# A change to a kernel

A Trainium2 kernel in raw Bass. Each change is traced through the code before it is run; then its result is given, and at the end why.

## The inputs

From the reference program:

~~~python
kernel_name = 'mk_gnn_resnorm_d4_gnn_r8_24d7ff'
~~~

The reference program's inputs, by name, type and shape:

~~~text
x: float32 [512, 512]
src: int32 [16384]
dst: int32 [16384]
edge_attr_4: float32 [16384, 4]
edge_attr_8: float32 [16384, 8]
L0_gnn_W: float32 [8, 64, 512]
L0_gnn_a: float32 [8, 128]
L1_gnn_Wq: float32 [512, 2048]
L1_gnn_bq: float32 [2048]
L1_gnn_Wk: float32 [512, 2048]
L1_gnn_bk: float32 [2048]
L1_gnn_Wv: float32 [512, 2048]
L1_gnn_bv: float32 [2048]
L1_gnn_Wskip: float32 [512, 2048]
L1_gnn_bskip: float32 [2048]
L1_gnn_Wlin: float32 [2048, 512]
L1_gnn_blin: float32 [512]
L1_gnn_gamma: float32 [512]
L1_gnn_beta: float32 [512]
L2_gnn_W_up0: float32 [128, 128]
L2_gnn_W_up1: float32 [128, 128]
L2_gnn_W_mlp1: float32 [8, 64]
L2_gnn_W_mlp2: float32 [64, 64]
L2_gnn_W_mlp3: float32 [64, 64]
L2_gnn_W_mlp4: float32 [64, 512]
L2_gnn_W_out0: float32 [256, 128]
L2_gnn_W_out1: float32 [256, 128]
L3_gnn_W1: float32 [512, 1024]
L3_gnn_att_src1: float32 [4, 256]
L3_gnn_att_dst1: float32 [4, 256]
L3_gnn_b1: float32 [1024]
L3_gnn_W2: float32 [1024, 1024]
L3_gnn_att_src2: float32 [4, 256]
L3_gnn_att_dst2: float32 [4, 256]
L3_gnn_b2: float32 [1024]
L3_gnn_fcW: float32 [1024, 512]
L3_gnn_fcb: float32 [512]
~~~

## The kernel

This version passes the check below. Parts that the changes do not touch are left out, as marked.

~~~python
from contextlib import ExitStack
import concourse.bass as bass
from concourse import mybir
F32 = mybir.dt.float32
F32R = mybir.dt.float32r
BF16 = mybir.dt.bfloat16
F16 = mybir.dt.float16
I32 = mybir.dt.int32
U32 = mybir.dt.uint32
ALU = mybir.AluOpType
ACT = mybir.ActivationFunctionType
AX = mybir.AxisListType
P = 128
N = 512
D = 512
E = 16384
NB = N // P
KB = D // P
ET = E // P
UNIT = 4 * P
NU = E // UNIT + NB - 1
REC = 16
NEG = -1.0e30
# ... lines 24 to 28 left out
MUL = 128
HID = 64
SILU_2MOM = 1.679177
SPLIT_PASSES = ((0, 0), (0, 1), (1, 0))
class Steps:
    def __init__(self, eng, sem, turn=0, per_turn=0):
        self.eng, self.sem, self.base, self.n, self.per_turn = eng, sem, turn * per_turn, 0, per_turn
    def link(self, instruction):
        self.mark(instruction)
        self.wait()
    def mark(self, instruction):
        instruction.then_inc(self.sem, 1)
        self.n += 1
    def wait(self):
        self.eng.wait_ge(self.sem, self.base + self.n)
    def done(self):
        assert self.n == self.per_turn, self.n
def graph_kernel(nc, x, src, dst, ea, ef, w0, a0, wq, bq, wk, bk, wv, bv, wskip, bskip, wlin, blin, gamma, beta,
# ... lines 47 to 49 left out
    with ctx:
        def sem(name):
            return ctx.enter_context(nc.semaphore(name))
        def sb(name, shape, dt=F32, where=ctx):
            return where.enter_context(nc.sbuf_tensor(name, shape, dt))
        ps = [ctx.enter_context(nc.psum_tensor(f"bank{b}", [P, 512], F32)) for b in range(8)]
        records = nc.dram_tensor("records", [(NU + 1) * UNIT, REC], F32)
        xup_dram = nc.dram_tensor("xup_dram", [N, 4 * MUL], F32)
        ident = sb("ident", [P, P])
        ones = sb("ones", [P, P])
        iota = sb("iota", [P, N])
# ... lines 61 to 69 left out
        s_stage = [sem(f"s_stage{b}") for b in range(2)]
        s_wh, s_split = sem("s_wh"), sem("s_split")
        s_b1 = sem("s_load_bias1")
        s_gate_dve, s_gate_pool, s_gate_sp = sem("s_gate_dve"), sem("s_gate_pool"), sem("s_gate_sp")
        def psum4(b):
            return ps[b][:, :].rearrange("p (c n) -> p c n", c=4)
        def layernorm(dve, s, s_var, s_std, src_t, dst_t):
            for c in range(NB):
                s.mark(dve.bn_stats(ln_stat[:, c, :], src_t[:, c, :]))
            s.wait()
            for c in range(NB):
                s.mark(dve.bn_aggr(ln_mv[:, c, :], ln_stat[:, c, :]))
            s.wait()
            dve.tensor_scalar(ln_std[:, :], ln_mv[:, :, 1], EPS, None, ALU.add).then_inc(s_var, 1)
# ... lines 84 to 88 left out
            s.wait()
# ... lines 90 to 93 left out
        wA, wB, wC = ([sb(f"w{n}{part}", [P, KB, D], F32R, lay1) for part in ("_hi", "_lo")] for n in "ABC")
# ... lines 95 to 108 left out
        def split_weights(pool, i, job):
            half, turn = job % 2, i * (3 - job % 2) + job // 2
            w = (wA, wB, wC, wA, wB)[job]
            pool.wait_ge(s_stage[half], turn * 16 + 16)
            pool.sem_inc(s_gate_pool, 1)
            pool.tensor_copy(w[0][:, :, :], stage[:, half, :, :]).then_inc(s_wh, 1)
            pool.wait_ge(s_wh, i * 5 + job + 1)
            pool.sem_inc(s_gate_pool, 1)
            pool.tensor_tensor(w[1][:, :, :], stage[:, half, :, :], w[0][:, :, :].bitcast(F32), ALU.subtract)\
                .then_inc(s_split, 1)
        with ExitStack() as c0:
# ... lines 120 to 160 left out
            s_idx, s_att, s_x, s_w0, s_a0, s_fill = (sem(n) for n in ("s_idx", "s_att", "s_x", "s_w0", "s_a0", "s_fill"))
            s_const, s_ident, s_iota, s_tot, s_off = (sem(n) for n in ("s_const", "s_ident", "s_iota", "s_tot", "s_off"))
            s_loc, s_pos, s_rec, s_cp = (sem(n) for n in ("s_loc", "s_pos", "s_rec", "s_cp"))
            s_sent = [sem(f"s_sent{b}") for b in range(2)]
            s_fillset, s_oh, s_ohfree, s_cnt, s_cs = (sem(n) for n in ("s_fillset", "s_oh", "s_ohfree", "s_cnt", "s_cs"))
            s_t0, s_t0c, s_xh, s_xhc, s_zero = (sem(n) for n in ("s_t0", "s_t0c", "s_xh", "s_xhc", "s_zero"))
            s_mT, s_mTc = sem("s_mT"), sem("s_mTc")
            s_v0, s_diag, s_sjb, s_ts, s_em, s_ex = (sem(n) for n in ("s_v0", "s_diag", "s_sjb", "s_ts", "s_em", "s_ex"))
            s_nm, s_xT, s_xTc, s_o, s_y, s_vl0 = (sem(n) for n in ("s_nm", "s_xT", "s_xTc", "s_o", "s_y", "s_vl0"))
            s_ln0, s_ln0r, s_lnx0, s_xT0, s_xT0c = (sem(n) for n in ("s_ln0", "s_ln0r", "s_lnx0", "s_xT0", "s_xT0c"))
            with nc.Block() as block:
# ... lines 172 to 195 left out
                def _(pool):
                    pool.iota(iota_i[:, :], pattern=[[1, N]], base=0, channel_multiplier=0).then_inc(s_iota, 1)
# ... lines 198 to 209 left out
                    pool.tensor_copy(rec[:, :, 12].bitcast(I32), src_i[:, :]).then_inc(s_rec, 1)
# ... lines 211 to 218 left out
                    def send(i, first):
                        for b in range(2):
                            if not first:
                                pool.wait_ge(s_sent[b], i * 64)
                            pool.tensor_copy(rbuf[:, b, :, :], rec[:, bass.ds(i * 8 + b * 4, 4), :]).then_inc(s_cp, 1)
                            pool.tensor_copy(ibuf[:, b, :], pos_i[:, bass.ds(i * 8 + b * 4, 4)]).then_inc(s_cp, 1)
                            pool.wait_ge(s_cp, i * 4 + b * 2 + 2)
                            pool.sem_inc(s_gate_pool, 1)
# ... lines 227 to 246 left out
                def _(pe):
# ... lines 248 to 272 left out
                    for c in range(NB):
                        pe.matmul(ps[4 + c][:, :], zero_b[:, 0:P], zero_b[:, :], start=True, stop=False,
                                  skip_group_check=True)
# ... lines 276 to 284 left out
                    for c in range(NB):
                        mm = pe.matmul(ps[4 + c][:, :], zero_b[:, 0:P], zero_b[:, :], start=False, stop=True,
                                       skip_group_check=True)
# ... lines 288 to 318 left out
                def _(act):
# ... lines 320 to 322 left out
                    for n in range(2 * KB):
                        act.wait_ge(s_t0, n + 1)
                        t = xT if n < KB else w0T
                        act.activation(t[:, n % KB, :], ps[n % 2][:, :], ACT.Copy).then_inc(s_t0c, 1)
                    for c in range(NB):
                        act.wait_ge(s_xh, c + 1)
                        act.activation(xh[:, c, :], ps[c % 2][:, :], ACT.Copy).then_inc(s_xhc, 1)
                    with act.Fori(0, H0) as h:
                        act.wait_ge(s_sjb, h + 1)
                        def tsum_step(c):
                            act.wait_ge(s_em, h * 4 + c + 1)
                            act.activation(tsum[:, c % 2, :], ps[0][:, :], ACT.Identity,
                                           bias=sij[:, 1, c, bass.ds(h, 1)]).then_inc(s_ts, 1)
# ... lines 336 to 339 left out
                        def evac_step(c):
                            act.wait_ge(s_xT, h * 4 + c + 1)
                            act.wait_ge(s_o, h * 4 + c + 1)
                            act.activation(exT[:, c % 2, :, :].rearrange("p g n -> p (g n)"), ps[2 + c % 2][:, :],
                                           ACT.Copy).then_inc(s_xTc, 1)
# ... lines 345 to 357 left out
                    for k in range(KB):
                        act.wait_ge(s_xT0, k + 1)
                        act.activation(xT[:, k, :], ps[k % 2][:, :], ACT.Copy).then_inc(s_xT0c, 1)
                @block.vector
                def _(dve):
# ... lines 363 to 378 left out
                    s.wait()
# ... lines 380 to 382 left out
                    s.wait()
# ... lines 384 to 395 left out
                    s.wait()
# ... lines 397 to 405 left out
                    with dve.Fori(0, ET // 4) as i:
                        for k in range(4):
# ... lines 408 to 410 left out
                            dve.tensor_scalar(ohs[:, k, :], iota_h[:, :], src_f[:, bass.ds(i * 4 + k, 1)], None,
                                              ALU.is_equal).then_inc(s_oh, 1)
                    dve.wait_ge(s_xhc, NB)
                    dve.wait_ge(s_a0, 32)
                    for c in range(NB):
                        for j in range(2):
                            s.mark(dve.tensor_tensor(prod[:, j, :], xh[:, c, :], a_b[:, j, :, :].rearrange("p h f -> p (h f)"), ALU.mult))
                        s.wait()
# ... lines 419 to 421 left out
                        s.wait()
# ... lines 423 to 425 left out
                    s.wait()
                    for c in range(NB):
                        ins = dve.tensor_scalar(nomask[:, c, :], count[:, c, :], 0.0, NEG, ALU.is_equal, ALU.mult)
                    ins.then_inc(s_cs, 1)
# ... lines 430 to 436 left out
                    with dve.Fori(0, H0) as h:
                        v = Steps(dve, s_vl0, h, 12)
                        dve.wait_ge(s_ts, h * 4 + 4)
                        dve.tensor_tensor(diag[:, :, :], ident[:, None, :].to_broadcast([P, NB, P]),
                                          sij[:, 0, :, bass.ds(h, 1)].to_broadcast([P, NB, P]), ALU.mult).then_inc(s_diag, 1)
                        def score(c):
                            dve.wait_ge(s_ts, h * 4 + c + 5)
                            dve.sem_inc(s_gate_dve, 1)
                            dve.tensor_tensor_reduce(esc[:, c % 2, :], tsum[:, c % 2, :], maskT[:, c, :], 1.0, -3.0e38,
                                                     ALU.mult, ALU.max, emx[:, c % 2:c % 2 + 1]).then_inc(s_em, 1)
# ... lines 447 to 452 left out
                            dve.tensor_scalar(nmx[:, c:c + 1], nmx[:, c:c + 1], -1.0, None, ALU.mult).then_inc(s_nm, 1)
                        def result(c):
# ... lines 455 to 457 left out
                            dve.scalar_tensor_tensor(y0[:, c, bass.ds(h * F0, F0)], ps[4 + c % 2][:, 0:F0],
                                                     rinv[:, c:c + 1], xs[:, c, bass.ds(h * F0, F0)],
                                                     ALU.mult, ALU.add).then_inc(s_y, 1)
# ... lines 461 to 472 left out
        with ExitStack() as c1:
# ... lines 474 to 491 left out
            s_bv, s_bTp, s_bT, s_xs1 = (sem(n) for n in ("s_bv", "s_bTp", "s_bT", "s_xs1"))
            s_full, s_free, s_hi, s_nm1, s_e1, s_c1, s_n1 = (sem(n) for n in ("s_full", "s_free", "s_hi", "s_nm1", "s_e1", "s_c1", "s_n1"))
            s_vt, s_vlo, s_xl, s_d1, s_h1v, s_xlast = (sem(n) for n in ("s_vt", "s_vlo", "s_xl", "s_d1", "s_h1v", "s_xlast"))
            s_ln1a, s_ln1ar, s_ln1b, s_ln1br = (sem(n) for n in ("s_ln1a", "s_ln1ar", "s_ln1b", "s_ln1br"))
# ... lines 496 to 498 left out
            with nc.Block() as block:
# ... lines 500 to 525 left out
                def _(pe):
# ... lines 527 to 536 left out
                    def product(bank, left, lcols, right, start=True, stop=True):
                        for k in range(KB):
                            for n, (a, b) in enumerate(SPLIT_PASSES):
                                mm = pe.matmul(bank, left[a][:, k, lcols], right[b][:, k, :],
                                               start=(start and k == 0 and n == 0),
                                               stop=(stop and k == KB - 1 and n == len(SPLIT_PASSES) - 1),
                                               skip_group_check=True)
# ... lines 544 to 584 left out
                    for c in range(NB):
                        for k in range(KB):
                            for part in range(2):
                                mm = pe.matmul(ps[c][:, k * P:(k + 1) * P], xa_s[part][:, k, c * P:(c + 1) * P], ident_r[:, :],
                                               start=False, stop=(k == KB - 1 and part == 1), skip_group_check=True)
                    mm.then_inc(s_xlast, 1)
                @block.scalar
                def _(act):
                    act.activation(xT_s[0][:, :, :], xT[:, :, :], ACT.Copy).then_inc(s_xs1, 1)
                    act.activation(ident_r[:, :], ident[:, :], ACT.Copy).then_inc(s_bT, 1)
                    act.wait_ge(s_bTp, 1)
                    act.activation(bT[:, :, :].rearrange("p a b -> p (a b)"), ps[4][:, 0:48], ACT.Copy).then_inc(s_bT, 1)
                    act.wait_ge(s_bT, 2)
                    with act.Fori(0, H1) as i:
                        h = act.snap((H1 - 1) - i)
                        for j, (t, base) in enumerate(((q_or_v, GQ), (k_or_p, GK))):
                            for c in range(KB):
                                act.wait_ge(s_full, i * GROUPS + base + c + 2)
                                act.activation(t[0][:, c, :], ps[4 + c][:, :], ACT.Identity,
                                               bias=bT[:, j, bass.ds(h * KB + c, 1)]).then_inc(s_hi, 1)
                        def scaled(c):
                            act.wait_ge(s_c1, i * 4 + c + 3)
                            act.activation(pn1[:, c, :], pc1[:, c % 2, :], ACT.Copy, scale=ri1[:, c:c + 1])\
                               .then_inc(s_n1, 1)
                        for c in range(NB):
                            act.wait_ge(s_nm1, i * 4 + c + 1)
                            act.wait_ge(s_c1, i * 4 + c + 1)
                            act.activation(pr1[:, c % 2, :], sm1[:, c % 2, :], ACT.Exp, bias=nm1[:, c:c + 1],
                                           scale=SCALE1).then_inc(s_e1, 1)
# ... lines 614 to 616 left out
                        for c in range(NB):
                            act.wait_ge(s_vt, i * 4 + c + 1)
                            act.activation(q_or_v[0][:, c, :], vt1[:, c % 2, :], ACT.Copy).then_inc(s_hi, 1)
                        for c in range(NB):
                            act.wait_ge(s_full, i * GROUPS + GT + c + 2)
                            act.activation(k_or_p[0][:, :, c * P:(c + 1) * P], psum4(4 + c), ACT.Copy).then_inc(s_hi, 1)
                        for c in range(KB):
                            act.wait_ge(s_full, i * GROUPS + GA + c + 2)
                            act.activation(xa_s[0][:, c, :], ps[4 + c][:, :], ACT.Identity,
                                           bias=bT[:, 2, bass.ds(h * KB + c, 1)]).then_inc(s_hi, 1)
# ... lines 627 to 629 left out
                def _(dve):
# ... lines 631 to 635 left out
                    dve.tensor_tensor(xT_s[1][:, :, :], xT[:, :, :], xT_s[0][:, :, :].bitcast(F32), ALU.subtract)\
                       .then_inc(s_xs1, 1)
                    dve.wait_ge(s_bT, 2)
                    with dve.Fori(0, H1) as i:
                        h = dve.snap((H1 - 1) - i)
                        v = Steps(dve, s_d1, i, 12)
                        def low(t, base, hi_base, bias):
                            for c in range(KB):
                                dve.wait_ge(s_hi, i * 20 + hi_base + c + 1)
                                dve.sem_inc(s_gate_dve, 1)
                                dve.scalar_tensor_tensor(t[1][:, c, :], ps[4 + c][:, :], bT[:, bias, bass.ds(h * KB + c, 1)],
                                                         t[0][:, c, :].bitcast(F32), ALU.add, ALU.subtract).then_inc(s_free, 1)
                        low(q_or_v, GQ, HQ, 0)
                        low(k_or_p, GK, HK, 1)
                        def score(c):
# ... lines 651 to 653 left out
                            dve.tensor_tensor_reduce(sm1[:, c % 2, :], ps[4 + c][:, :], nomask[:, c, :], 1.0, -3.0e38,
                                                     ALU.add, ALU.max, mx1[:, c:c + 1]).then_inc(s_free, 1)
                            dve.wait_ge(s_free, i * GROUPS + GS + c + 5)
                            dve.tensor_scalar(nm1[:, c:c + 1], mx1[:, c:c + 1], -SCALE1, None, ALU.mult).then_inc(s_nm1, 1)
                        def weigh(c):
# ... lines 659 to 661 left out
                            v.link(dve.tensor_tensor_reduce(pc1[:, c % 2, :], pr1[:, c % 2, :], count[:, c, :], 1.0, 0.0,
                                                            ALU.mult, ALU.add, dn1[:, c:c + 1]))
                            v.link(dve.tensor_scalar(dn1[:, c:c + 1], dn1[:, c:c + 1], 1.0e-30, None, ALU.max))
                            v.link(dve.reciprocal(ri1[:, c:c + 1], dn1[:, c:c + 1]))
# ... lines 666 to 674 left out
                        v.done()
                        dve.wait_ge(s_bv, 16)
                        def v_low(c):
                            dve.wait_ge(s_hi, i * 20 + HV + c + 1)
                            dve.tensor_tensor(q_or_v[1][:, c, :], vt1[:, c % 2, :], q_or_v[0][:, c, :].bitcast(F32),
                                              ALU.subtract).then_inc(s_vlo, 1)
                        for c in range(NB):
# ... lines 682 to 686 left out
                            dve.tensor_tensor(vt1[:, c % 2, :], ps[4 + c][:, :], bvb[:, bass.ds(h, 1), :].rearrange("p a c -> p (a c)"),
                                              ALU.add).then_inc(s_vt, 1)
# ... lines 689 to 692 left out
                        for c in range(NB):
                            dve.wait_ge(s_hi, i * 20 + HT + c + 1)
                            dve.tensor_tensor(k_or_p[1][:, :, c * P:(c + 1) * P], psum4(4 + c),
                                              k_or_p[0][:, :, c * P:(c + 1) * P].bitcast(F32), ALU.subtract).then_inc(s_free, 1)
                        low(xa_s, GA, HA, 2)
                    s = Steps(dve, s_h1v)
                    dve.wait_ge(s_xlast, 1)
                    for c in range(NB):
                        s.mark(dve.tensor_copy(h1[:, c, :], ps[c][:, :]))
                    s.wait()
                    layernorm(dve, s, s_ln1a, s_ln1ar, h1, h1)
                    for c in range(NB):
                        s.mark(dve.tensor_tensor(h1[:, c, :], h1[:, c, :], gamma_b[:, :], ALU.mult))
                    s.wait()
                    for c in range(NB):
                        s.mark(dve.tensor_tensor(h1[:, c, :], h1[:, c, :], beta_b[:, :], ALU.add))
                    s.wait()
                    for c in range(NB):
                        s.mark(dve.tensor_tensor(h1[:, c, :], h1[:, c, :], xs[:, c, :], ALU.add))
                    s.wait()
                    layernorm(dve, s, s_ln1b, s_ln1br, h1, xs)
        lay1.close()
        lay3 = ExitStack()
        w31_sb = sb("w31_sb", [P, KB, W3], F32, lay3)
        w32_sb = sb("w32_sb", [P, W3 // P, W3], F32, lay3)
        fcw_sb = sb("fcw_sb", [P, W3 // P, D], F32, lay3)
        fcb_b = sb("fcb_b", [P, D], F32, lay3)
        b3row = sb("b3row", [W3 // P, 2, P], F32, lay3)
        s_w3 = [sem(f"s_w3_{n}") for n in range(3)]
        s_b3 = sem("s_b3")
        with ExitStack() as c2:
            def t2(name, shape, dt=F32):
                return sb(name, shape, dt, c2)
# ... lines 726 to 733 stand in the diff
            rb = t2("rb", [P, 2, 4, REC])
            sg = t2("sg", [P, 2, 4, 4 * MUL])
# ... lines 736 to 752 stand in the diff
            assert NU == 2 * LOOPS + 1
            with nc.Block() as block:
                @block.sync
                def _(sp):
                    sp.dma_start(wup[:, 0, :], wup0).then_inc(s_w2, 16)
# ... lines 758 to 765 stand in the diff
                        sp.wait_ge(s_msg, u * 4 + 4)
                        sp.sem_inc(s_gate_sp, 1)
                        sp.dma_start(rb[:, b, :, :], records.ap()[bass.ds(u * UNIT, UNIT), :].rearrange("(p t) k -> p t k", p=P))\
                            .then_inc(s_rl[b], 16)
                    load(0, 0)
                    load(1, 1)
                    sp.wait_ge(s_upc, NB)
                    sp.dma_start(xup_dram.ap().rearrange("(c p) d -> p c d", p=P), xup[:, :, :]).then_inc(s_xup, 16)
                    sp.dma_start(w31_sb[:, :, :], w31.rearrange("(k p) c -> p k c", p=P)).then_inc(s_w3[0], 16)
                    sp.dma_start(w32_sb[:, :, :], w32.rearrange("(k p) c -> p k c", p=P)).then_inc(s_w3[1], 16)
                    sp.dma_start(fcw_sb[:, :, :], fcw.rearrange("(k p) c -> p k c", p=P)).then_inc(s_w3[2], 16)
                    sp.dma_start(fcb_b[:, :], fcb.partition_broadcast(P)).then_inc(s_b3, 16)
                    sp.dma_start(b3row[:, 0, :], b31.rearrange("(c p) -> c p", p=P)).then_inc(s_b3, 16)
                    sp.dma_start(b3row[:, 1, :], b32.rearrange("(c p) -> c p", p=P)).then_inc(s_b3, 16)
                    with sp.Fori(0, LOOPS) as j:
                        load(j * 2 + 2, 0)
# ... lines 782 to 804 stand in the diff
                        for c in range(NB):
                            part = xs[:, c, 0:MUL] if m == 0 else xs[:, c, MUL + m - 1:D:3]
                            mm = pe.transpose(ps[m % 2][:, c * P:(c + 1) * P], part, ident[:, :])
                        mm.then_inc(s_uT, 1)
                    pe.wait_ge(s_uTc, 4)
                    for c in range(NB):
                        if c >= 2:
                            pe.wait_ge(s_upc, c - 1)
                        for m in range(4):
                            mm = pe.matmul(ps[2 + c % 2][:, m * MUL:(m + 1) * MUL], uT[:, m, c * P:(c + 1) * P],
                                           wup[:, min(m, 1), :], start=True, stop=True)
                        mm.then_inc(s_up, 1)
                    pe.wait_ge(s_upc, NB)
                    def edge_mlp(u, turn, b, step):
                        if step == 0:
                            pe.wait_ge(s_rl[b], turn * 16 + 16)
# ... lines 821 to 857 stand in the diff
                    weights(0, 0, 0)
# ... lines 859 to 870 stand in the diff
                            pe.wait_ge(s_mT2c, m - 1)
                        for g in range(NB):
                            col = (g * 8 + m) * MUL
                            mm = pe.transpose(ps[4 + m % 2][:, g * P:(g + 1) * P], acc[:, col:col + MUL], ident[:, :])
                        mm.then_inc(s_mT2, 1)
                    pe.wait_ge(s_mT2c, 8)
                    for c in range(NB):
                        if c >= 2:
                            pe.wait_ge(s_o2c, c - 1)
                        for m in range(4):
                            a, b = (0, 1) if m == 0 else (1 + m, 4 + m)
                            for half, blk in enumerate((a, b)):
                                mm = pe.matmul(ps[c % 2][:, m * MUL:(m + 1) * MUL], mT[:, blk, c * P:(c + 1) * P],
                                               wout[:, min(m, 1), half, :], start=(half == 0), stop=(half == 1))
                        mm.then_inc(s_o2, 1)
                @block.scalar
                def _(act):
# ... lines 888 to 911 stand in the diff
                    root(act, s_ln2, s_ln2r)
# ... lines 913 to 945 stand in the diff
                        for half in range(2):
# ... lines 947 to 964 stand in the diff
                        sc2 = 1.0 / (16.0 * 10.0)
                        s.mark(dve.scalar_tensor_tensor(y2[:, c, 0:MUL], ps[c % 2][:, 0:MUL], sc2, xs[:, c, 0:MUL], ALU.mult, ALU.add))
                        dve.scalar_tensor_tensor(y2[:, c, MUL:].rearrange("p (v m) -> p m v", m=3),
                                                 ps[c % 2][:, MUL:].rearrange("p (m v) -> p m v", m=3), sc2,
                                                 xs[:, c, MUL:].rearrange("p (v m) -> p m v", m=3),
                                                 ALU.mult, ALU.add).then_inc(s_o2c, 1)
                    s.wait()
                    dve.wait_ge(s_o2c, NB)
                    layernorm(dve, s, s_ln2, s_ln2r, y2, xs)
        with ExitStack() as c3:
            def t3_(name, shape, dt=F32):
                return sb(name, shape, dt, c3)
            K3 = W3 // P
            FB = F3 // P
            att_b = t3_("att_b", [P, 2, 2, H3, F3])
            b3T = t3_("b3T", [P, 2, K3])
            hs3 = t3_("hs3", [P, NB, W3])
            o3T = [t3_("o3T0", [P, K3, N]), w31_sb[:, :, :].rearrange("p k (a n) -> p (k a) n", n=N)]
            sd3 = t3_("sd3", [P, 2, NB, H3])
            diag3 = t3_("diag3", [P, NB, P])
            ts3, l3, lm3, e3, pc3 = (t3_(n, [P, 2, N]) for n in ("ts3", "l3", "lm3", "e3", "pc3"))
            pn3 = t3_("pn3", [P, NB, N])
            junk3 = pn3[:, :, :].rearrange("p c (a f) -> p (c a) f", f=F3)
            pT3 = t3_("pT3", [P, NB, N])
            mx3, nm3, dn3, ri3 = (t3_(n, [P, 4]) for n in ("mx3", "nm3", "dn3", "ri3"))
            hcur = t3_("hcur", [P, NB, F3])
            y3 = hs3[:, :, 0:D]
            s_att3, s_b3p, s_b3T, s_loops, s_y3, s_out = (sem(n) for n in ("s_att3", "s_b3p", "s_b3T", "s_loops", "s_y3", "s_out"))
            s_ln3, s_ln3r, s_x3, s_x3c, s_v3 = (sem(n) for n in ("s_ln3", "s_ln3r", "s_x3", "s_x3c", "s_v3"))
            q = {n: sem(f"s3_{n}") for n in ("hp", "hc", "dg", "bc", "t", "l", "e", "nm", "c", "n", "p", "pc", "g", "oc",
                                             "cur", "v", "vl")}
            NH = 2 * NB
            def conv_tensor(pe, j, w_sb, kc, in_T):
                for c in range(NB):
                    for half in range(2):
                        n = 2 * c + half
                        if n >= 2 or j:
                            pe.wait_ge(q["hc"], j * NH + n - 1)
                        for k in range(kc):
                            mm = pe.matmul(ps[n % 2][:, :], in_T[:, k, c * P:(c + 1) * P],
                                           w_sb[:, k, half * 512:(half + 1) * 512], start=(k == 0), stop=(k == kc - 1))
                        mm.then_inc(q["hp"], 1)
                with pe.Fori(j * H3, (j + 1) * H3) as t:
# ... lines 1008 to 1026 left out
            def conv_scalar(act, j, out_T):
                for n in range(2 * NB):
                    act.wait_ge(q["hp"], j * NH + n + 1)
                    act.activation(hs3[:, n // 2, (n % 2) * 512:(n % 2 + 1) * 512], ps[n % 2][:, :], ACT.Copy)\
                        .then_inc(q["hc"], 1)
                with act.Fori(j * H3, (j + 1) * H3) as t:
                    h = t - j * H3
                    act.wait_ge(q["bc"], t + 1)
                    def plus(c):
                        act.wait_ge(q["l"], t * 4 + c + 1)
                        act.activation(ts3[:, c % 2, :], ps[2][:, :], ACT.Identity, bias=sd3[:, 1, c, bass.ds(h, 1)])\
# ... lines 1038 to 1042 left out
                    def transposed(c):
                        act.wait_ge(q["p"], t * 4 + c + 5)
                        act.wait_ge(q["g"], t * 2 + 2)
                        act.activation(pT3[:, :, c * P:(c + 1) * P], psum4(4 + c % 2), ACT.Copy).then_inc(q["pc"], 1)
# ... lines 1047 to 1058 left out
                    for f in range(FB):
                        act.wait_ge(q["g"], t * 2 + f + 3)
                        act.activation(out_T[:, bass.ds(h * FB + f, 1), :].rearrange("p a n -> p (a n)"), ps[6 + f][:, :],
                                       ACT.Relu, bias=b3T[:, j, bass.ds(h * FB + f, 1)]).then_inc(q["oc"], 1)
            def conv_pool(pool, j):
                pool.wait_ge(q["hc"], (j + 1) * NH)
                with pool.Fori(j * H3, (j + 1) * H3) as t:
                    h = t - j * H3
                    pool.wait_ge(q["g"], t * 2 + 2)
                    pool.sem_inc(s_gate_pool, 1)
                    pool.tensor_copy(hcur[:, :, :], hs3[:, :, bass.ds(h * F3, F3)]).then_inc(q["cur"], 1)
                    for c in range(NB):
                        pool.wait_ge(q["c"], t * 4 + c + 3)
                        pool.wait_ge(q["p"], t * 4 + c + 1)
                        pool.sem_inc(s_gate_pool, 1)
                        pool.tensor_scalar(pn3[:, c, :], pc3[:, c % 2, :], ri3[:, c:c + 1], 1.0, ALU.mult, ALU.mult)\
                            .then_inc(q["n"], 1)
            def conv_vector(dve, j):
                s = Steps(dve, q["v"], j, NB * 2 * H3)
                for c in range(NB):
                    dve.wait_ge(q["hc"], j * NH + 2 * c + 2)
                    for h in range(H3):
                        for e in range(2):
                            s.mark(dve.tensor_tensor_reduce(junk3[:, 2 * h + e, :], hs3[:, c, h * F3:(h + 1) * F3],
                                                            att_b[:, j, e, h, :], 1.0, 0.0, ALU.mult, ALU.add,
                                                            sd3[:, e, c, h:h + 1]))
                    s.wait()
                with dve.Fori(j * H3, (j + 1) * H3) as t:
                    h = t - j * H3
                    v = Steps(dve, q["vl"], t, 16)
                    dve.wait_ge(q["t"], t * 4 + 4)
                    dve.tensor_tensor(diag3[:, :, :], ident[:, None, :].to_broadcast([P, NB, P]),
                                      sd3[:, 0, :, bass.ds(h, 1)].to_broadcast([P, NB, P]), ALU.mult).then_inc(q["dg"], 1)
                    def score(c):
                        dve.wait_ge(q["t"], t * 4 + c + 5)
                        dve.scalar_tensor_tensor(l3[:, c % 2, :], ts3[:, c % 2, :], 0.2, ts3[:, c % 2, :],
                                                 ALU.mult, ALU.max).then_inc(q["l"], 1)
# ... lines 1096 to 1098 left out
                        v.link(dve.tensor_tensor_reduce(lm3[:, c % 2, :], l3[:, c % 2, :], nomask[:, c, :], 1.0, -3.0e38,
                                                        ALU.add, ALU.max, mx3[:, c:c + 1]))
                        dve.tensor_scalar(nm3[:, c:c + 1], mx3[:, c:c + 1], -1.0, None, ALU.mult).then_inc(q["nm"], 1)
# ... lines 1102 to 1119 left out
            with nc.Block() as block:
# ... lines 1121 to 1159 left out
                def _(act):
                    for k in range(KB):
                        act.wait_ge(s_loops, k + 1)
                        act.activation(xT[:, k, :], ps[k % 2][:, :], ACT.Copy).then_inc(s_x3, 1)
                    act.wait_ge(s_b3p, 1)
                    act.activation(b3T[:, :, :].rearrange("p a b -> p (a b)"), ps[3][:, 0:2 * K3], ACT.Copy).then_inc(s_b3T, 1)
# ... lines 1166 to 1174 left out
                def _(dve):
# ... lines 1176 to 1179 left out
                    s.wait()
                    for c in range(NB):
                        s.mark(dve.tensor_scalar(nomask[:, c, :], count[:, c, :], 0.0, NEG, ALU.is_equal, ALU.mult))
                    s.wait()
# ... lines 1184 to 1193 left out
                    s.wait()
                    for c in range(NB):
                        s.mark(dve.tensor_tensor(y3[:, c, :], y3[:, c, :], xs[:, c, :], ALU.add))
                    s.wait()
# ... lines 1198 to 1222 left out
~~~

## The check

Each version is built for the chip and then run in the instruction-level simulator with its race detector on. The run must end, and the outputs must be finite and agree with the reference within bounds. A version can fail by a data race, a semaphore race, a deadlock, NaN or inf, wrong values, a read of memory that it has not written, or a refusal by the build. The simulator fills memory that was never written with NaN and refuses most reads of bytes that still belong to an earlier tile.

## Change 1, to the kernel above

~~~diff
--- before.py
+++ after.py
@@ -726,8 +726,9 @@
             wup = t2("wup", [P, 2, MUL])
             wmA = t2("wmA", [8, HID])
             wmB = t2("wmB", [HID, HID])
-            wmC = t2("wmC", [HID, HID])
-            wm4_sb = t2("wm4_sb", [HID, 4 * MUL])
+            wmC = t2("wmC", [HID, 2, HID])
+            wm4_sb = t2("wm4_sb", [P, 4 * MUL])
+            wm4_s = [t2(f"wm4{part}", [P, 4 * MUL], F32R) for part in ("_hi", "_lo")]
             wout = t2("wout", [P, 2, 2, MUL])
             uT = t2("uT", [P, 4, N])
             xup = t2("xup", [P, NB, 4 * MUL])
@@ -736,17 +737,24 @@
             efT = t2("efT", [8, UNIT])
             hA = t2("hA", [HID, UNIT])
             hB = t2("hB", [HID, UNIT])
-            h3 = t2("h3", [HID, 2, UNIT])
+            hC = t2("hC", [P, UNIT])
+            upper = t2("upper", [P, 1])
+            h3 = t2("h3", [P, 2, UNIT], F32R)
             oh = t2("oh", [P, 2, P])
-            msg = t2("msg", [P, 2, 8, MUL])
-            dot = t2("dot", [P, 2, 3, MUL])
+            oh_r = t2("oh_r", [P, 2, P], F32R)
+            msg = t2("msg", [P, 2, 5, MUL])
+            p3f = t2("p3f", [P, 2, 3, MUL])
+            p3_s = [t2(f"p3{part}", [P, 2, 3, MUL], F32R) for part in ("_hi", "_lo")]
+            part4 = t2("part4", [P, 2, 3, MUL])
+            dot = t2("dot", [P, 2, 2, MUL])
             acc = t2("acc", [P, NB * 8 * MUL])
-            mT = t2("mT", [P, 8, N])
-            y2 = t2("y2", [P, NB, D])
+            mT = sg[:, :, :, :].rearrange("p b k d -> p (b k) d")
+            y2 = uT
             s_w2, s_uT, s_uTc, s_up, s_upc, s_xup = (sem(n) for n in ("s_w2", "s_uT", "s_uTc", "s_up", "s_upc", "s_xup"))
             s_rl = [sem(f"s_rl{b}") for b in range(2)]
-            s_sg = [sem(f"s_sg{b}") for b in range(2)]
-            s_m, s_mc, s_w, s_msg, s_sc, s_fl, s_d2, s_d2v = (sem(n) for n in ("s_m", "s_mc", "s_w", "s_msg", "s_sc", "s_fl", "s_d2", "s_d2v"))
+            s_sg = [[sem(f"s_sg{b}{k}") for k in range(4)] for b in range(2)]
+            s_h3, s_part4, s_dot, s_dotp, s_p3, s_p3h, s_p3l = (sem(n) for n in ("s_h3", "s_part4", "s_dot", "s_dotp", "s_p3", "s_p3h", "s_p3l"))
+            s_m, s_mc, s_w, s_msg, s_sc, s_fl, s_d2 = (sem(n) for n in ("s_m", "s_mc", "s_w", "s_msg", "s_sc", "s_fl", "s_d2"))
             s_mT2, s_mT2c, s_o2, s_o2c = (sem(n) for n in ("s_mT2", "s_mT2c", "s_o2", "s_o2c"))
             s_ln2, s_ln2r, s_w4, s_gate_pe = (sem(n) for n in ("s_ln2", "s_ln2r", "s_w4", "s_gate_pe"))
             LOOPS = (NU - 1) // 2
@@ -758,8 +766,9 @@
                     sp.dma_start(wup[:, 1, :], wup1).then_inc(s_w2, 16)
                     sp.dma_start(wmA[:, :], wm1).then_inc(s_w2, 16)
                     sp.dma_start(wmB[:, :], wm2).then_inc(s_w2, 16)
-                    sp.dma_start(wmC[:, :], wm3).then_inc(s_w2, 16)
-                    sp.dma_start(wm4_sb[:, :], wm4).then_inc(s_w2, 16)
+                    for half in range(2):
+                        sp.dma_start(wmC[:, half, :], wm3).then_inc(s_w2, 16)
+                        sp.dma_start(wm4_sb[half * HID:(half + 1) * HID, :], wm4).then_inc(s_w2, 16)
                     for j, w in enumerate((wout0, wout1)):
                         sp.dma_start(wout[:, j, :, :], w.rearrange("(k p) v -> p k v", p=P)).then_inc(s_w2, 16)
                     def load(u, b):
@@ -782,23 +791,50 @@
                         load(j * 2 + 3, 1)
                 @block.gpsimd
                 def _(pool):
-                    def gather(u, turn, b):
-                        pool.wait_ge(s_rl[b], turn * 16 + 16)
-                        pool.sem_inc(s_gate_pool, 1)
+                    def gather(turn, b, k):
+                        if k == 0:
+                            pool.wait_ge(s_rl[b], turn * 16 + 16)
+                            pool.sem_inc(s_gate_pool, 1)
+                        pool.indirect_dma_start(sg[:, b, k, :], None, xup_dram.ap()[:, :],
+                                                bass.IndirectOffsetOnAxis(ap=rb[:, b, k, 12:13].bitcast(I32), axis=0))\
+                            .then_inc(s_sg[b][k], 16)
+                    def dots(u, k):
+                        p, d = part4[:, k % 2, :, :], dot[:, k % 2, :, :]
+                        pool.wait_ge(s_part4, u * 4 + k + 1)
+                        pool.wait_ge(s_msg, u * 4 + k + 7)
+                        pool.tensor_tensor(d[:, 0, :], p[:, 0, :], p[:, 1, :], ALU.add).then_inc(s_dotp, 1)
+                        pool.wait_ge(s_dotp, u * 4 + k + 1)
+                        pool.tensor_tensor(d[:, 1, :], d[:, 0, :], p[:, 2, :], ALU.add).then_inc(s_dot, 1)
+                    def low_h3(u, b):
+                        pool.wait_ge(s_mc, u * 5 + 5)
+                        pool.tensor_tensor(h3[:, b, :], hC[:, :], h3[:, b, :].bitcast(F32), ALU.subtract)\
+                            .then_inc(s_h3, 1)
+                    def unit(u, next_turn, b, more):
                         for k in range(4):
-                            pool.indirect_dma_start(sg[:, b, k, :], None, xup_dram.ap()[:, :],
-                                                    bass.IndirectOffsetOnAxis(ap=rb[:, b, k, 12:13].bitcast(I32), axis=0))\
-                                .then_inc(s_sg[b], 16)
+                            dots(u, k)
+                            if k == 2:
+                                low_h3(u + 1, 1 - b)
+                            if more:
+                                pool.wait_ge(s_h3, u + 3) if k == 2 else pool.wait_ge(s_dot, u * 4 + k + 3)
+                                pool.sem_inc(s_gate_pool, 1)
+                                gather(next_turn, 1 - b, k)
+                    low_h3(0, 0)
+                    pool.wait_ge(s_h3, 2)
                     pool.wait_ge(s_xup, 16)
-                    gather(0, 0, 0)
-                    with pool.Fori(0, LOOPS) as j:
-                        gather(j * 2 + 1, j, 1)
-                        gather(j * 2 + 2, j + 1, 0)
-                    pool.wait_ge(s_sg[0], 64 * (LOOPS + 1))
-                    pool.wait_ge(s_sg[1], 64 * LOOPS)
+                    for k in range(4):
+                        gather(0, 0, k)
+                    unit(0, 0, 0, True)
+                    with pool.Fori(0, LOOPS - 1) as j:
+                        unit(j * 2 + 1, j + 1, 1, True)
+                        unit(j * 2 + 2, j + 1, 0, True)
+                    unit(NU - 2, LOOPS, 1, True)
+                    unit(NU - 1, 0, 0, False)
+                    for k in range(4):
+                        pool.wait_ge(s_sg[0][k], 16 * (LOOPS + 1))
+                        pool.wait_ge(s_sg[1][k], 16 * LOOPS)
                 @block.tensor
                 def _(pe):
-                    pe.wait_ge(s_w2, 16 * 8)
+                    pe.wait_ge(s_w2, 16 * 10)
                     for m in range(4):
                         if m >= 2:
                             pe.wait_ge(s_uTc, m - 1)
@@ -821,37 +857,49 @@
                             for k in range(4):
                                 mm = pe.transpose(ps[6][0:8, k * P:(k + 1) * P], rb[:, b, k, 0:8], ident[:, :])
                         else:
-                            pe.wait_ge(s_mc, u * 4 + step)
+                            pe.wait_ge(s_mc, u * 5 + step)
                             pe.sem_inc(s_gate_pe, 1)
-                            w, t = ((wmA, efT), (wmB, hA), (wmC, hB))[step - 1]
-                            mm = pe.matmul(ps[6 + step % 2][0:HID, :], w[:, :], t[:, :], start=True, stop=True)
+                            w, t = ((wmA[:, :], efT), (wmB[:, :], hA), (wmC[:, :, :].rearrange("p a c -> p (a c)"), hB))[step - 1]
+                            mm = pe.matmul(ps[6 + step % 2][0:w.shape[1], :], w, t[:, :], start=True, stop=True)
                         mm.then_inc(s_m, 1)
                     def weights(u, b, k):
                         if k == 0:
-                            pe.wait_ge(s_mc, u * 4 + 4)
+                            pe.wait_ge(s_h3, u + 2)
                         pe.wait_ge(s_msg, u * 4 + k + 7)
-                        pe.matmul(ps[4 + k % 2][:, :], h3[:, b, k * P:(k + 1) * P], wm4_sb[:, :],
-                                  start=True, stop=True).then_inc(s_w, 1)
+                        for part in range(2):
+                            mm = pe.matmul(ps[4 + k % 2][:, :], h3[:, b, k * P:(k + 1) * P], wm4_s[part][:, :],
+                                           start=(part == 0), stop=(part == 1))
+                        mm.then_inc(s_w, 1)
                     def scatter(u, b, k):
                         if k == 0:
                             pe.wait_ge(s_fl, u + 1)
                         pe.wait_ge(s_msg, u * 4 + k + 9)
-                        for half in range(2):
-                            mm = pe.matmul(ps[2 * b + half][:, :], oh[:, k % 2, :],
-                                           msg[:, k % 2, 4 * half:4 * half + 4, :].rearrange("p a v -> p (a v)"),
-                                           start=(k == 0), stop=(k == 3))
+                        pe.matmul(ps[2 * b][:, :], oh[:, k % 2, :], msg[:, k % 2, 0:4, :].rearrange("p a v -> p (a v)"),
+                                  start=(k == 0), stop=(k == 3))
+                        pe.matmul(ps[2 * b + 1][:, 0:MUL], oh[:, k % 2, :], msg[:, k % 2, 4, :],
+                                  start=(k == 0), stop=(k == 3), skip_group_check=True)
+                    def scatter_p3(u, b, k):
+                        pe.wait_ge(s_p3l, u * 4 + k + 1)
+                        for part in range(2):
+                            mm = pe.matmul(ps[2 * b + 1][:, MUL:], oh_r[:, k % 2, :],
+                                           p3_s[part][:, k % 2, :, :].rearrange("p a v -> p (a v)"),
+                                           start=False, stop=(k == 3 and part == 1), skip_group_check=True)
                         mm.then_inc(s_sc, 1)
                     def unit(u, next_turn, b):
                         edge_mlp(u + 1, next_turn, 1 - b, 0)
                         weights(u, b, 1)
+                        edge_mlp(u + 1, next_turn, 1 - b, 1)
                         scatter(u, b, 0)
-                        edge_mlp(u + 1, next_turn, 1 - b, 1)
+                        scatter_p3(u, b, 0)
+                        edge_mlp(u + 1, next_turn, 1 - b, 2)
                         weights(u, b, 2)
-                        edge_mlp(u + 1, next_turn, 1 - b, 2)
                         scatter(u, b, 1)
+                        scatter_p3(u, b, 1)
                         edge_mlp(u + 1, next_turn, 1 - b, 3)
                         weights(u, b, 3)
                         scatter(u, b, 2)
+                        scatter_p3(u, b, 2)
+                        scatter(u, b, 3)
                     pe.wait_ge(s_w4, 1)
                     for step in range(4):
                         edge_mlp(0, 0, 0, step)
@@ -859,12 +907,12 @@
                     unit(0, 0, 0)
                     with pe.Fori(0, LOOPS) as j:
                         weights(j * 2 + 1, 1, 0)
-                        scatter(j * 2, 0, 3)
+                        scatter_p3(j * 2, 0, 3)
                         unit(j * 2 + 1, j + 1, 1)
                         weights(j * 2 + 2, 0, 0)
-                        scatter(j * 2 + 1, 1, 3)
+                        scatter_p3(j * 2 + 1, 1, 3)
                         unit(j * 2 + 2, j + 1, 0)
-                    scatter(NU - 1, 0, 3)
+                    scatter_p3(NU - 1, 0, 3)
                     pe.wait_ge(s_fl, NU + 2)
                     for m in range(8):
                         if m >= 2:
@@ -888,24 +936,61 @@
                     act.sem_inc(s_msg, 8)
                     act.sem_inc(s_sc, 2)
                     act.sem_inc(s_fl, 2)
+                    act.sem_inc(s_h3, 1)
+                    act.sem_inc(s_dot, 2)
                     for m in range(4):
                         act.wait_ge(s_uT, m + 1)
                         act.activation(uT[:, m, :], ps[m % 2][:, :], ACT.Copy).then_inc(s_uTc, 1)
                     for c in range(NB):
                         act.wait_ge(s_up, c + 1)
                         act.activation(xup[:, c, :], ps[2 + c % 2][:, :], ACT.Copy, scale=MUL ** -0.5).then_inc(s_upc, 1)
-                    def edge_mlp(u, b):
-                        act.wait_ge(s_m, u * 4 + 1)
-                        act.activation(efT[:, :], ps[6][0:8, :], ACT.Copy).then_inc(s_mc, 1)
-                        for step, t, scale in ((1, hA[:, :], 8 ** -0.5), (2, hB[:, :], SILU_2MOM * HID ** -0.5),
-                                               (3, h3[:, b, :], SILU_2MOM * HID ** -0.5)):
-                            act.wait_ge(s_m, u * 4 + step + 1)
-                            act.activation(t, ps[6 + step % 2][0:HID, :], ACT.Silu, scale=scale).then_inc(s_mc, 1)
-                    edge_mlp(0, 0)
-                    edge_mlp(1, 1)
-                    with act.Fori(0, LOOPS) as j:
-                        edge_mlp(j * 2 + 2, 0)
-                        edge_mlp(j * 2 + 3, 1)
+                    def edge_mlp(u, b, step):
+                        act.wait_ge(s_m, u * 4 + step + 1)
+                        src_ps = ps[6 + step % 2]
+                        if step == 0:
+                            act.activation(efT[:, :], src_ps[0:8, :], ACT.Copy).then_inc(s_mc, 1)
+                        elif step < 3:
+                            act.activation((hA, hB)[step - 1][:, :], src_ps[0:HID, :], ACT.Silu,
+                                           scale=(8 ** -0.5, SILU_2MOM * HID ** -0.5)[step - 1]).then_inc(s_mc, 1)
+                        else:
+                            act.wait_ge(s_h3, u + 1)
+                            act.activation(hC[:, :], src_ps[:, :], ACT.Silu, scale=SILU_2MOM * HID ** -0.5).then_inc(s_mc, 1)
+                            act.wait_ge(s_mc, u * 5 + 4)
+                            act.activation(h3[:, b, :], hC[:, :], ACT.Copy, scale=upper[:, :]).then_inc(s_mc, 1)
+                    def products(u, turn, b, k):
+                        act.wait_ge(s_rl[b], turn * 16 + 16)
+                        act.wait_ge(s_sg[b][k], turn * 16 + 16)
+                        act.wait_ge(s_dot, u * 4 + k + 1)
+                        for m in range(3):
+                            ins = act.activation(part4[:, k % 2, m, :], sg[:, b, k, (1 + m) * MUL:(2 + m) * MUL], ACT.Copy,
+                                                 scale=rb[:, b, k, 9 + m:10 + m])
+                        ins.then_inc(s_part4, 1)
+                    def high(u, k):
+                        act.wait_ge(s_p3, u * 4 + k + 1)
+                        act.activation(p3_s[0][:, k % 2, :, :], p3f[:, k % 2, :, :], ACT.Copy).then_inc(s_p3h, 1)
+                    def unit(u, turn, next_turn, b, more):
+                        edge_mlp(u + 1, 1 - b, 0)
+                        products(u, turn, b, 1)
+                        high(u, 0)
+                        edge_mlp(u + 1, 1 - b, 1)
+                        products(u, turn, b, 2)
+                        high(u, 1)
+                        edge_mlp(u + 1, 1 - b, 2)
+                        products(u, turn, b, 3)
+                        high(u, 2)
+                        edge_mlp(u + 1, 1 - b, 3)
+                        if more:
+                            products(u + 1, next_turn, 1 - b, 0)
+                        high(u, 3)
+                    for step in range(4):
+                        edge_mlp(0, 0, step)
+                    products(0, 0, 0, 0)
+                    unit(0, 0, 0, 0, True)
+                    with act.Fori(0, LOOPS - 1) as j:
+                        unit(j * 2 + 1, j, j + 1, 1, True)
+                        unit(j * 2 + 2, j + 1, j + 1, 0, True)
+                    unit(NU - 2, LOOPS - 1, LOOPS, 1, True)
+                    unit(NU - 1, LOOPS, 0, 0, False)
                     for m in range(8):
                         act.wait_ge(s_mT2, m + 1)
                         act.activation(mT[:, m, :], ps[4 + m % 2][:, :], ACT.Copy).then_inc(s_mT2c, 1)
@@ -913,33 +998,37 @@
                 @block.vector
                 def _(dve):
                     s = Steps(dve, s_d2)
-                    dve.wait_ge(s_w2, 16 * 8)
+                    dve.memset(upper[0:HID, :], 0.0)
+                    dve.memset(upper[HID:P, :], 1.0)
+                    dve.wait_ge(s_w2, 16 * 10)
                     c4 = SILU_2MOM * HID ** -0.5
-                    dve.tensor_scalar(wm4_sb[:, 0:3 * MUL], wm4_sb[:, 0:3 * MUL], c4, None, ALU.mult)
-                    dve.tensor_scalar(wm4_sb[:, 3 * MUL:], wm4_sb[:, 3 * MUL:], c4 * 3.0 ** -0.5, None, ALU.mult).then_inc(s_w4, 1)
+                    s.mark(dve.tensor_scalar(wm4_sb[:, 0:3 * MUL], wm4_sb[:, 0:3 * MUL], c4, None, ALU.mult))
+                    s.link(dve.tensor_scalar(wm4_sb[:, 3 * MUL:], wm4_sb[:, 3 * MUL:], c4 * 3.0 ** -0.5, None, ALU.mult))
+                    s.link(dve.tensor_copy(wm4_s[0][:, :], wm4_sb[:, :]))
+                    dve.tensor_tensor(wm4_s[1][:, :], wm4_sb[:, :], wm4_s[0][:, :].bitcast(F32), ALU.subtract).then_inc(s_w4, 1)
                     s.link(dve.memset(acc[:, :], 0.0))
-                    def messages(v, u, turn, b, k):
+                    def messages(u, turn, b, k):
                         y = [rb[:, b, k, 8 + m:9 + m] for m in range(4)]
                         feat, w, out_ = sg[:, b, k, :], ps[4 + k % 2], msg[:, k % 2, :, :]
                         if k == 0:
                             dve.wait_ge(s_rl[b], turn * 16 + 16)
-                            dve.wait_ge(s_sg[b], turn * 64 + 64)
-                        d = dot[:, k % 2, :, :]
-                        dve.wait_ge(s_msg, u * 4 + k + 7)
-                        v.link(dve.tensor_scalar(d[:, 0, :], feat[:, MUL:2 * MUL], y[1], None, ALU.mult))
-                        v.link(dve.scalar_tensor_tensor(d[:, 1, :], feat[:, 2 * MUL:3 * MUL], y[2], d[:, 0, :], ALU.mult, ALU.add))
-                        v.mark(dve.scalar_tensor_tensor(d[:, 2, :], feat[:, 3 * MUL:4 * MUL], y[3], d[:, 1, :], ALU.mult, ALU.add))
+                        dve.wait_ge(s_sg[b][k], turn * 16 + 16)
                         dve.wait_ge(s_sc, u * 4 + k + 1)
-                        dve.tensor_scalar(oh[:, k % 2, :], iota[:, 0:P], rb[:, b, k, 13:14], None, ALU.is_equal)
                         dve.wait_ge(s_w, u * 4 + k + 1)
+                        dve.scalar_tensor_tensor(p3f[:, k % 2, :, :], w[:, None, 2 * MUL:3 * MUL].to_broadcast([P, 3, MUL]),
+                                                 y[0], feat[:, MUL:].rearrange("p (m v) -> p m v", m=3),
+                                                 ALU.mult, ALU.mult).then_inc(s_p3, 1)
+                        for t in (oh, oh_r):
+                            dve.tensor_scalar(t[:, k % 2, :], iota[:, 0:P], rb[:, b, k, 13:14], None, ALU.is_equal)
                         dve.scalar_tensor_tensor(out_[:, 0, :], w[:, 0:MUL], y[0], feat[:, 0:MUL], ALU.mult, ALU.mult)
                         for m in range(3):
                             dve.scalar_tensor_tensor(out_[:, 2 + m, :], w[:, MUL:2 * MUL], y[1 + m], feat[:, 0:MUL],
                                                      ALU.mult, ALU.mult)
-                        dve.scalar_tensor_tensor(out_[:, 5:8, :], w[:, None, 2 * MUL:3 * MUL].to_broadcast([P, 3, MUL]), y[0],
-                                                 feat[:, MUL:].rearrange("p (m v) -> p m v", m=3), ALU.mult, ALU.mult)
-                        v.wait()
-                        dve.tensor_tensor(out_[:, 1, :], w[:, 3 * MUL:4 * MUL], d[:, 2, :], ALU.mult).then_inc(s_msg, 1)
+                        dve.wait_ge(s_dot, u * 4 + k + 3)
+                        dve.tensor_tensor(out_[:, 1, :], w[:, 3 * MUL:4 * MUL], dot[:, k % 2, 1, :], ALU.mult).then_inc(s_msg, 1)
+                        dve.wait_ge(s_p3h, u * 4 + k + 1)
+                        dve.tensor_tensor(p3_s[1][:, k % 2, :, :], p3f[:, k % 2, :, :], p3_s[0][:, k % 2, :, :].bitcast(F32),
+                                          ALU.subtract).then_inc(s_p3l, 1)
                     def flush(u, b):
                         base = dve.value_load(ubase[0:1, bass.ds(u, 1)], min_val=0, max_val=(NB - 1) * 8 * MUL)
                         dve.wait_ge(s_sc, u * 4 + 4 + 2)
@@ -947,18 +1036,14 @@
                             t = acc[:, bass.ds(base + half * 512, 512)]
                             ins = dve.tensor_tensor(t, ps[2 * b + half][:, :], t, ALU.add)
                         ins.then_inc(s_fl, 1)
-                    v = Steps(dve, s_d2v)
                     for k in range(4):
-                        messages(v, 0, 0, 0, k)
+                        messages(0, 0, 0, k)
                     with dve.Fori(0, LOOPS) as j:
-                        v = Steps(dve, s_d2v, j + 1 - 1, 24)
-                        v.base = v.base + 12
                         for b, u, turn in ((1, j * 2 + 1, j), (0, j * 2 + 2, j + 1)):
                             for k in range(4):
-                                messages(v, u, turn, b, k)
+                                messages(u, turn, b, k)
                                 if k == 0:
                                     flush(u - 1, 1 - b)
-                        v.done()
                     flush(NU - 1, 0)
                     for c in range(NB):
                         dve.wait_ge(s_o2, c + 1)
~~~

### Trace

Step 1, the diff in order.
- Tiles: `wmC` becomes `[HID, 2, HID]`, `wm4_sb` spans 128 partitions. `wm4_s`, `hC`, `upper`, `oh_r`, `p3f`, `p3_s`, `part4` are new. `h3` is `[P, 2, UNIT]` F32R, `msg` has 5 blocks, `dot` 2. `mT` becomes a view of `sg`, `y2` becomes `uT`.
- Semaphores: `s_sg` is 2x4; `s_h3, s_part4, s_dot, s_dotp, s_p3, s_p3h, s_p3l` arrive; `s_d2v` goes.
- sync: `wm3` and `wm4` are loaded twice each.
- gpsimd: gathers per k, `dots`, `low_h3`, peeled loop.
- tensor: `s_mc` per unit is 5; `weights` takes two F32R passes; scatter is split in `scatter` and `scatter_p3`; the unit is reordered.
- scalar: `edge_mlp` by step, `products`, `high`, seeds for `s_h3` and `s_dot`.
- vector: `upper`, the split of `wm4`, new `messages`, `Steps` v removed.

Step 2, space and constants. Added per partition: 256 + 4096 + 2048 + 4 + 1024 + 3072 + 6144 + 3072 = 19716 bytes. Removed: 3072 (`msg`) + 1024 (`dot`) + 16384 (`mT`) + 8192 (`y2`) = 28672. The total shrinks. NU = 32 + 3 = 35, LOOPS = 17. Twelve more semaphores bring the visible sum to 145, against the 256 on the core, of which some are reserved.

Step 3, setup. DMAs on `s_w2`: 2 + 2 + 4 + 2 = 10, which matches `16 * 10`. Both halves of `wm4_sb` are written before the 128-partition scaling. The two scalings end with a `link`, the copy is linked, and the subtract increments `s_w4`. Who writes `upper` before ACT reads it? The two DVE memsets at partitions 0 and 64 precede the `s_w4` instruction on the same engine; PE waits `s_w4` before any `edge_mlp`, and ACT reads `upper` only after `s_m` 4. Ordered.

Step 4, arithmetic of `h3`. `wmC` viewed as `[64, 128]` gives `ps[7][0:128]` with two copies of the same rows. ACT writes `h3 = hC * upper`: zero below, rounded hC above. Pool then writes `hC - h3`: rounded hC below, the remainder above. Against duplicated `wm4` hi and lo the sum is (hi+lo)(whi+wlo), the right product. Both operands are F32R, the output is fp32 in PSUM. The Pool operands are all SBUF. The in-place subtract uses one identical pattern, so it is elementwise safe.

Step 5, `s_mc` and `s_h3`. Per unit ACT adds efT 1, hA 2, hB 3, hC 4, h3 5. PE step s waits `u*5+s`; `low_h3` waits `u*5+5`. `s_h3` starts at 1, so after `low_h3(u)` it is u+2: `weights` waits exactly that. ACT waits u+1 before hC, meaning `low_h3(u-1)` has finished reading hC. Is `h3[b]` still read by `weights(u-2, 3)` when ACT rewrites it? ACT first waits `s_m` from `edge_mlp(u, 3)`, which PE issues in unit u-1, after those matmuls; the Trainium skill's TensorE page states that matmuls complete in program order. Safe. ps[7] at step 1 of u+1 waits `s_mc` 5u+6, past the hC read.

Step 6, double buffers, with n = 4u+k. `part4`: ACT waits `s_dot` n+1, seed 2, hence dots n-2. `dot`: Pool waits `s_msg` n+7, seed 8, hence message n-2. `msg`, `oh`, `oh_r`, `p3f`, `p3_s`: DVE waits `s_sc` n+1, seed 2, hence `scatter_p3` n-2, behind `scatter` n-2 on PE. `high` follows `s_p3`, so it inherits that. Banks 4 and 5: every read of `w` precedes the `s_msg` increment. The seeds come from ACT before any signal that lets Pool increment, so no mixed increments are unordered.

Step 7, `sg` and `rb` reuse. The gather for u+1, k = 0 follows `s_dot` 4u+3, i.e. dots(u,0), which waited message(u-1,2); slot 0 was read by message(u-1,0). k = 1 follows message(u-1,3). k = 2 waits `s_h3` u+3 instead; `low_h3(u+1)` comes after dots(u,2) on Pool, so it is stronger. k = 3 is later still. ACT's `products(u-1,k)` are behind `s_part4`. For `rb`, `load` waits 4u+4, which is message(u-2,3); that message waited dots(u-2,3), so ACT's reads are done, and `oh_r` is written ahead of `s_msg`.

Step 8, can the four engines block each other? In unit u ACT runs edge 0, products 1, high 0, edge 1, products 2, high 1, edge 2, products 3, high 2, edge 3, products(u+1,0), high 3.
- edge 2 needs PE past `scatter_p3(u,0)`, which needs high 0 and dots 0: both earlier.
- high 2 needs `weights(u,2)`, which needs PE edge 2, fed by ACT edge 1, and message 0.
- edge 3 needs `scatter_p3(u,1)`: high 1 and dots 1 are earlier.
- Pool's `low_h3(u+1)` needs ACT edge 3, which needs dots 1 through products 3, not dots 3. No ring.
- products(u+1,0) needs dots(u,2) and gather 0, both ahead of Pool's block on `low_h3`.
- PE's `scatter(u,3)` before `weights(u+1,0)` needs message(u,3): dots 3 waits products 3 and message 1. It also sits behind `low_h3(u+1)`, served by ACT edge 3, and PE issued that step before `weights(u,3)`.
- flush(u-1) after message(u,0) needs `scatter_p3(u-1,3)`, issued right after `weights(u,0)`. Closed.

Step 9, first and last trips. First: Pool waits `s_mc` 5 and `s_h3` 2, then gathers unit 0; ACT finishes four edge steps before `products(0,0)`. Middle, j = 5: Pool unit 11 gathers turn 6 on b = 0 for unit 12; correct. Last: the loops of 16 reach u = 32, then 33 gathers turn 17 and 34 gathers none. Edge unit 35 runs on PE, ACT and Pool alike; `load` of 35 makes `s_rl[1]` 18 * 16 = 288, equal to 17*16+16. Final waits 16*18 and 16*17 match 18 and 17 gathers.

Step 10, bank 2b+1. `scatter` k = 0 with start=True writes columns 0:128; `scatter_p3` uses start=False on 128:512. Would it add to the sums of unit u-2? The PSUM page of the Trainium skill says that a first matmul clears the bits of its whole 2 KiB bank over the written quadrants, so at k = 0 the other columns are overwritten, and k = 1..3 accumulate. Only one start is issued per unit in that bank. `s_fl` u+1 protects against flush(u-2), and the flush waits the last `s_sc`.

Step 11, aliases. `mT` rows are written after `s_mT2`, which follows `s_fl` NU+2, hence after every message, product and gather. `y2` over `uT` is written after `s_o2`, long after the up-projection matmuls; the shapes `[P,4,512]` agree. The block order 5, 6, 7 of `acc` is kept by columns 128:512.

Step 12, weighing. No fault stands. The riskiest access is the start=False write into columns 128:512, closed by the bank-wide clear of `start=(k == 0)`. Second is the crowded wait graph, closed in step 8. The forecast is a pass, with some doubt left for builder checks that cannot be seen.

Verdict before the run: it passes the check (chance of passing: 83 in 100).

### Result

The version passed the check.

## Why change 1 passed

A near version failed with a data race:

~~~text
RaceCondition: Serialization hazard (Pool instruction with Q7 core 4 reading SBUF partitions 64-79 then Pool instruction with Q7 core 0 reading SBUF partitions 64-79): the earlier instruction completes at semaphore $191 >= 16 and engine Pool has only waited for $191 >= 0 when the current instruction issues; two Q7 cores both reading, or both writing, the same 16 SBUF partitions at the same time can corrupt data and hang the Pool engine (seen on trn2 hardware). Make the Pool engine wait for the earlier instruction's completion before it issues the current one.
Earlier instruction:
[cut]
~~~

From that version to this one:

~~~diff
--- before.py
+++ after.py
@@ -739,4 +739,5 @@
             hB = t2("hB", [HID, UNIT])
             hC = t2("hC", [P, UNIT])
+            upper = t2("upper", [P, 1])
             h3 = t2("h3", [P, 2, UNIT], F32R)
             oh = t2("oh", [P, 2, P])
@@ -807,15 +808,14 @@
                     def low_h3(u, b):
                         pool.wait_ge(s_mc, u * 5 + 5)
-                        pool.tensor_tensor(h3[HID:P, b, :], hC[HID:P, :], h3[HID:P, b, :].bitcast(F32), ALU.subtract)\
+                        pool.tensor_tensor(h3[:, b, :], hC[:, :], h3[:, b, :].bitcast(F32), ALU.subtract)\
                             .then_inc(s_h3, 1)
                     def unit(u, next_turn, b, more):
                         for k in range(4):
                             dots(u, k)
-                            pool.wait_ge(s_dot, u * 4 + k + 3)
                             if k == 2:
                                 low_h3(u + 1, 1 - b)
-                                pool.wait_ge(s_h3, u + 3)
-                            pool.sem_inc(s_gate_pool, 1)
                             if more:
+                                pool.wait_ge(s_h3, u + 3) if k == 2 else pool.wait_ge(s_dot, u * 4 + k + 3)
+                                pool.sem_inc(s_gate_pool, 1)
                                 gather(next_turn, 1 - b, k)
                     low_h3(0, 0)
@@ -957,5 +957,5 @@
                             act.activation(hC[:, :], src_ps[:, :], ACT.Silu, scale=SILU_2MOM * HID ** -0.5).then_inc(s_mc, 1)
                             act.wait_ge(s_mc, u * 5 + 4)
-                            act.activation(h3[:, b, :], hC[:, :], ACT.Copy).then_inc(s_mc, 1)
+                            act.activation(h3[:, b, :], hC[:, :], ACT.Copy, scale=upper[:, :]).then_inc(s_mc, 1)
                     def products(u, turn, b, k):
                         act.wait_ge(s_rl[b], turn * 16 + 16)
@@ -999,4 +999,6 @@
                 def _(dve):
                     s = Steps(dve, s_d2)
+                    dve.memset(upper[0:HID, :], 0.0)
+                    dve.memset(upper[HID:P, :], 1.0)
                     dve.wait_ge(s_w2, 16 * 10)
                     c4 = SILU_2MOM * HID ** -0.5
~~~

The place where it could most easily have broken is `low_h3` on Pool. It runs between gathers whose completion Pool has not yet waited for when it issues.

The near version subtracted `h3[HID:P, b, :]`. Per the message, core 0 then read partitions 64-79 while an earlier Pool instruction had core 4 reading them. Cores are counted from the operand's start partition, so starting at 64 shifts the core map. As printed, the message does not name the pair. A completion of 16 on a semaphore for which Pool has waited only to 0 fits a gather with `.then_inc(s_sg[b][k], 16)`, likely still open when `low_h3` issues. The near version's `s_dot` and `s_h3` waits do not cover `s_sg`.

Here the subtract takes `h3[:, b, :]` and `hC[:, :]`, which start at partition 0, so core 4 serves 64-79 in both instructions. Full width needs a zero lower half. The memsets of `upper` and `scale=upper[:, :]` supply it, so that half becomes hC and the upper half the remainder.

The deciding rule, that two Q7 cores may not read the same 16 partitions without a completion wait, is stated by the message. The simulator pass does not establish chip behaviour (not run).

The trace in hindsight. The forecast was right. The weak point is step 4: it found the full-width subtract legal ("The Pool operands are all SBUF") and the arithmetic sound, but never asked which Q7 core reads which partitions, so the real risk went unclosed. Steps 5 to 9 carry the forecast; their waits and counts recount correctly, for example `weights` at `s_h3` u+2 and the 18 and 17 gathers. The pass settles the doubt about builder checks in step 12.

To carry over. When a change adds a Pool compute instruction on a partition slice near gathers that Pool has not waited for, map Q7 cores from the slice's start partition and check that no different core reads the same 16 partitions.
